# A change to a kernel

A Trainium2 kernel in raw Bass. Each change is traced through the code before it is run; then its result is given, and at the end why.

## The inputs

From the reference program:

~~~python
kernel_name = 'mk_recurrent_d1_jaxref_r8_b316b1'
~~~

The reference program's inputs, by name, type and shape:

~~~text
L0_attn_u: float32 [4, 256, 256]
L0_attn_W_in: float32 [1156, 256]
L0_attn_W_conv: float32 [640, 1, 4]
L0_attn_b_conv: float32 [640]
L0_attn_dt_bias: float32 [4]
L0_attn_A_log: float32 [4]
L0_attn_D: float32 [4]
L0_attn_norm_w: float32 [512]
L0_attn_W_out: float32 [256, 512]
L0_ffn_wg: float32 [256, 8]
L0_ffn_fc1_w: float32 [8, 256, 1024]
L0_ffn_fc1_b: float32 [8, 1024]
L0_ffn_fc2_w: float32 [8, 1024, 256]
L0_ffn_fc2_b: float32 [8, 256]
~~~

## The kernel

This version passes the check below. Parts that the changes do not touch are left out, as marked.

~~~python
from contextlib import ExitStack
import concourse.bass as bass
from concourse import mybir
F32 = mybir.dt.float32
BF16 = mybir.dt.bfloat16
I32 = mybir.dt.int32
U32 = mybir.dt.uint32
ALU = mybir.AluOpType
ACT = mybir.ActivationFunctionType
AX_X = mybir.AxisListType.X
P = 128
TAPS = 4
EPS = 1e-5
DROPPED = float(1 << 20)
def layer(nc, x, w_in_t, w_small, head_params, channel_params, w_out_t,
          fc1_w, fc1_b, fc2_w, fc2_b, out):
    TOKENS, DM = x.shape
    KD = DM // P
    TILES = TOKENS // P
    HEADS = head_params.shape[1] // 3
    DI = w_out_t.shape[0]
    HT = DI // P
    STATE = (w_in_t.shape[1] - 2 * DI - HEADS) // 2
    EXPERTS, _, HIDDEN = fc1_w.shape
    FT = HIDDEN // P
    CHOICES = 2
    CAP = CHOICES * TOKENS // EXPERTS
    SLOTS = EXPERTS * CAP
    CH = CAP // P
    REC = DM + 2
    SPAN = 512
    SPANS = TOKENS // SPAN
    TPS = SPAN // P
    SEQ = 256
    NSMALL = HEADS + EXPERTS
    CTILES = HT + 1
    assert HT == HEADS and STATE == 64 and CH == 2 and KD == 2
    slots_dram = nc.dram_tensor("expert_slots", [SLOTS, REC], F32).ap()
    moe_dram = nc.dram_tensor("moe_rows", [CHOICES * TOKENS, DM], F32).ap()
    with ExitStack() as ctx:
        def sb(name, shape, dt=F32):
            return ctx.enter_context(nc.sbuf_tensor(name, shape, dt))
        def sem(name):
            return ctx.enter_context(nc.semaphore(name))
        bank = [ctx.enter_context(nc.psum_tensor(f"bank{i}", [P, 512], F32)) for i in range(8)]
        x_sb = sb("x_sb", [P, TILES, DM])
# ... lines 47 to 52 left out
        wout = sb("wout", [P, HT, DM])
        zs = sb("zs", [P, HT, TOKENS])
        xc = sb("xc", [P, HT, TOKENS])
        bc = sb("bc", [P, TOKENS])
        c_low = sb("c_low", [STATE, TOKENS])
        conv = sb("conv", [P, 2, SPAN])
        ident = sb("ident", [P, P])
        later = sb("later", [P, P])
        upto = sb("upto", [P, P])
        ones = sb("ones", [P, STATE])
# ... lines 63 to 79 left out
        slot_i = sb("slot_i", [P, CHOICES * TILES], I32)
        dtw = sb("dtw", [P, 10, TILES, HEADS])
        a_exp = sb("a_exp", [P, HEADS])
# ... lines 83 to 99 stand in the diff
        b1 = sb("b1", [P, 2, FT])
        b2 = sb("b2", [P, 2, DM])
        slots = sb("slots", [P, 2, CH, REC])
# ... lines 103 to 112 stand in the diff
        wout_loaded = sem("wout_loaded")
        zeros_ready = sem("zeros_ready")
# ... lines 115 to 130 left out
        gates_ready = sem("gates_ready")
        scattered = [sem(f"scattered{i}") for i in range(4)]
# ... lines 133 to 138 stand in the diff
        c_moved = [sem(f"c_moved{i}") for i in range(SPANS)]
# ... lines 140 to 164 stand in the diff
        bias_loaded = [sem(f"bias_loaded{u}") for u in range(2)]
        slots_loaded = [sem(f"slots_loaded{u}") for u in range(2)]
        slots_t_psum = sem("slots_t_psum")
        slots_t_ready = sem("slots_t_ready")
        fc1_psum = sem("fc1_psum")
# ... lines 170 to 178 stand in the diff
        moe_loaded = [[sem(f"moe_loaded{k}{i}") for i in range(4)] for k in range(CHOICES)]
# ... lines 180 to 186 stand in the diff
        slots_v = slots_dram.rearrange("(e h p) r -> e p h r", p=P, h=CH)
        win_v = w_in_t.rearrange("(k p) c -> p k c", p=P)
# ... lines 189 to 196 stand in the diff
            return heads[:, 2 * HEADS + h:2 * HEADS + h + 1]
        def tap(c, j):
            return chan[:, c * TAPS + j:c * TAPS + j + 1]
        def conv_bias(c):
# ... lines 201 to 213 stand in the diff
            return next(j for j, (_, m, nn) in enumerate(XBC) if (m, nn) == (c, n)) + 1
        block = ctx.enter_context(nc.Block())
        @block.sync
        def _(sp):
# ... lines 218 to 223 left out
            sp.wait_ge(zeros_ready, 1)
            for i in range(SLOTS // (4 * P)):
                dst = slots_dram[i * 4 * P:(i + 1) * 4 * P, :].rearrange("(p r) c -> p (r c)", p=P)
                sp.dma_start(dst, zeros[:, :]).then_inc(dram_cleared, 16)
            for i in range(CHOICES * TOKENS // (4 * P)):
                dst = moe_dram[i * 4 * P:(i + 1) * 4 * P, :].rearrange("(p r) c -> p (r c)", p=P)
# ... lines 230 to 245 stand in the diff
                sp.wait_ge(conv_read, convolved(HT, n))
                span = slice(n * SPAN, (n + 1) * SPAN)
                sp.dma_start(c_low[:, span], bc[STATE:2 * STATE, span]).then_inc(c_moved[n], 16)
                if n == 0:
                    load_weights(1, 1)
            for s in scattered:
# ... lines 252 to 278 stand in the diff
            def step(ins):
                done[0] += 1
                return ins.then_inc(pool_steps, 1)
# ... lines 282 to 309 left out
            pool.wait_ge(gates_ready, CHOICES)
            pool.wait_ge(slots_known, 1)
            pool.wait_ge(dram_cleared, 16 * (SLOTS + CHOICES * TOKENS) // (4 * P))
            for q in range(CHOICES * TILES):
                k, t = divmod(q, TILES)
                nc.gpsimd.indirect_dma_start(
# ... lines 316 to 331 stand in the diff
                        out=moe_dram,
                        out_offset=bass.IndirectOffsetOnAxis(ap=row_i[:, u, h:h + 1].bitcast(U32), axis=0),
# ... lines 334 to 344 stand in the diff
            act.dma_start(heads[:, :], head_params[0:1, :].to_broadcast([P, 3 * HEADS])).then_inc(small_loaded, 16)
            act.dma_start(chan[:, :], channel_params).then_inc(small_loaded, 16)
# ... lines 347 to 366 left out
            for i, (kind, m, n) in enumerate(PROJ):
                src = bank[PROJ_BANKS[i % 4]]
# ... lines 369 to 371 left out
                else:
# ... lines 373 to 376 left out
                    nc.scalar.activation(conv[:, j % 2, :], src[:, :], ACT.Copy, scale=tap(m, TAPS - 1)
                                         ).then_inc(tap_ready, 1)
                    j += 1
            conv_silu(j - 2)
            conv_silu(j - 1)
# ... lines 382 to 439 stand in the diff
            for i in range(4):
                t = slice(2 * i, 2 * i + 2)
                act.wait_ge(moe_summed, i + 1)
                nc.scalar.activation(moe[:, 1, t, :], moe[:, 0, t, :], ACT.Silu).then_inc(moe_silu, 1)
        @block.vector
        def _(dve):
            chained = [0]
            def link(ins):
                chained[0] += 1
                ins.then_inc(dve_steps, 1)
                dve.wait_ge(dve_steps, chained[0])
            def step(ins):
                chained[0] += 1
                ins.then_inc(dve_steps, 1)
# ... lines 454 to 521 left out
            V.scalar_tensor_tensor(a_dt[:, :, :], dt_sb[:, :, :], -1.0,
                                   a_exp[:, :].unsqueeze(1).to_broadcast([P, TILES, HEADS]),
                                   ALU.mult, ALU.mult).then_inc(a_dt_ready, 1)
# ... lines 525 to 527 left out
            link(V.tensor_tensor(place[:, 1, :, :], places, place[:, 0, :, :], ALU.add))
            link(V.tensor_tensor(place[:, 2, :, :], place[:, 1, :, :], slot0[:, :, :], ALU.add))
# ... lines 530 to 631 stand in the diff
                t = slice(2 * i, 2 * i + 2)
                V.tensor_tensor(moe[:, 0, t, :], moe[:, 0, t, :], moe[:, 1, t, :], ALU.add).then_inc(moe_summed, 1)
            dve.wait_ge(dve_steps, chained[0])
            add_choices(0)
            for i in range(4):
                t = slice(2 * i, 2 * i + 2)
# ... lines 638 to 645 stand in the diff
            pe.wait_ge(masks_ready, 8)
            for t in range(TILES):
# ... lines 648 to 650 left out
                for k in range(KD):
                    last = T.transpose(bank[t % 2][:, k * P:(k + 1) * P], rec[:, 0, t, k * P:(k + 1) * P], ident[:, :])
                last.then_inc(xn_t_psum, 1)
            pe.wait_ge(small_loaded, 48)
            for t in range(TILES):
                pe.wait_ge(xn_t_ready, t + 1)
                for k in range(KD):
                    last = T.matmul(bank[3][:, t * NSMALL:(t + 1) * NSMALL], xn_t[:, k, t * P:(t + 1) * P],
                                    wsmall[:, k, :], start=(k == 0), stop=(k == KD - 1))
            last.then_inc(small_psum, 1)
            def place_products():
# ... lines 662 to 666 left out
                for n in range(q - 1):
                    dst = bank[2][:, (n + 1) * EXPERTS:q * EXPERTS].rearrange("p (q e) -> p q e", e=EXPERTS)
                    last = T.matmul(dst, ones16[:, :],
                                    hot[:, n, :].unsqueeze(1).to_broadcast([P, q - 1 - n, EXPERTS]),
                                    start=False, stop=(n == q - 2))
# ... lines 672 to 678 stand in the diff
                    if before == "z":
                        pe.wait_ge(z_ready, i - 3)
                    else:
                        pe.wait_ge(conv_ready, convolved(mm, nn))
                c = col0(kind, m)
                for k in range(KD):
                    last = T.matmul(bank[PROJ_BANKS[i % 4]][:, :], win[:, k, c:c + P], xn_t[:, k, n * SPAN:(n + 1) * SPAN],
                                    start=(k == 0), stop=(k == KD - 1))
                last.then_inc(proj_psum, 1)
            pe.wait_ge(a_dt_ready, 1)
# ... lines 689 to 808 stand in the diff
    from concourse.bass_utils import run_bass_kernel_spmd
# ... lines 810 to 837 left out
~~~

## The check

Each version is built for the chip and then run in the instruction-level simulator with its race detector on. The run must end, and the outputs must be finite and agree with the reference within bounds. A version can fail by a data race, a semaphore race, a deadlock, NaN or inf, wrong values, a read of memory that it has not written, or a refusal by the build. The simulator fills memory that was never written with NaN and refuses most reads of bytes that still belong to an earlier tile.

## Change 1, to the kernel above

~~~diff
--- before.py
+++ after.py
@@ -83,17 +83,20 @@
         a_dt = sb("a_dt", [P, TILES, HEADS])
         dt_sb = sb("dt_sb", [P, TILES, HEADS])
         decay = sb("decay", [P, TILES, HEADS])
-        steps = sb("steps", [P, 2, HEADS, P])
-        seg = sb("seg", [P, 2, HEADS, P])
-        cb = sb("cb", [P, 2, P])
-        xs = sb("xs", [P, 2, HEADS, P])
+        a_upto = sb("a_upto", [P, HEADS, P])
+        x_chunk = sb("x_chunk", [P, HT, P])
+        bc_chunk = sb("bc_chunk", [P, P])
+        mix = sb("mix", [P, HEADS, P])
+        cb = sb("cb", [P, P])
+        xs = sb("xs", [P, HEADS, P])
         xd = sb("xd", [P, HEADS, P])
         b_tok = sb("b_tok", [P, STATE])
         state = sb("state", [STATE, HEADS, P])
         c_dec = sb("c_dec", [STATE, HEADS, P])
-        g = sb("g", [P, 2, HT, P])
-        gsq = sb("gsq", [P, 2, HT, P])
-        s_out = sb("s_out", [P, TILES, DM])
+        g = sb("g", [P, HT, P])
+        gsq = sb("gsq", [P, HT, P])
+        gsum = sb("gsum", [P, P])
+        s_out = sb("s_out", [P, TILES, DM + 1])
         rms = sb("rms", [P, 4, TILES])
         w1 = sb("w1", [P, 2, KD, HIDDEN])
         w2 = sb("w2", [P, 2, FT, DM])
@@ -103,10 +106,11 @@
         slots_t = sb("slots_t", [P, 2, KD, CAP])
         hid = sb("hid", [P, FT, CAP])
         eo = sb("eo", [P, 2, CH, DM])
-        row_t = sb("row_t", [P, 2, CH])
+        gate = sb("gate", [P, 2, CH])
+        row_t = sb("row_t", [P, CH])
         row_i = sb("row_i", [P, 2, CH], I32)
-        moe = zs[:, :, :].rearrange("p a (t c) -> p (a t) c", c=DM)
-        moe = moe.rearrange("p (k t) c -> p k t c", k=CHOICES)
+        result = sb("result", [P, 2, 2, DM])
+        moe = w1[:, :, :, :].rearrange("p u k f -> p u (k f)").rearrange("p u (t c) -> p u t c", c=DM)
         x_loaded = [sem(f"x_loaded{i}") for i in range(2)]
         small_loaded = sem("small_loaded")
         win_loaded = [sem(f"win_loaded{i}") for i in range(2)]
@@ -133,6 +137,7 @@
         proj_psum = sem("proj_psum")
         proj_read = sem("proj_read")
         tap_ready = sem("tap_ready")
+        conv_steps = sem("conv_steps")
         conv_ready = sem("conv_ready")
         conv_read = sem("conv_read")
         z_ready = sem("z_ready")
@@ -140,25 +145,28 @@
         a_dt_ready = sem("a_dt_ready")
         decay_psum = sem("decay_psum")
         decay_ready = sem("decay_ready")
-        steps_ready = sem("steps_ready")
+        a_upto_ready = sem("a_upto_ready")
+        chunk_staged = sem("chunk_staged")
         wout_scaled = sem("wout_scaled")
         xt_psum = sem("xt_psum")
         xs_ready = sem("xs_ready")
+        xd_ready = sem("xd_ready")
+        cb_psum = sem("cb_psum")
+        cb_ready = sem("cb_ready")
         seg_psum = sem("seg_psum")
         seg_ready = sem("seg_ready")
-        cb_psum = sem("cb_psum")
-        cb_ready = sem("cb_ready")
         mix_ready = sem("mix_ready")
-        b_tok_psum = sem("b_tok_psum")
+        last_in_psum = sem("last_in_psum")
         b_tok_ready = sem("b_tok_ready")
-        cdec_psum = sem("cdec_psum")
         cexp_ready = sem("cexp_ready")
         cdec_ready = sem("cdec_ready")
         state_psum = sem("state_psum")
         state_ready = sem("state_ready")
         y_psum = sem("y_psum")
+        y_read = sem("y_read")
         g_ready = sem("g_ready")
         gsq_ready = sem("gsq_ready")
+        gsum_ready = sem("gsum_ready")
         s_psum = sem("s_psum")
         s_ready = sem("s_ready")
         w_loaded = [[sem(f"w{j}_loaded{u}") for u in range(2)] for j in (1, 2)]
@@ -170,9 +178,8 @@
         hid_ready = sem("hid_ready")
         fc2_psum = sem("fc2_psum")
         fc2_read = sem("fc2_read")
-        rows_step = sem("rows_step")
-        xd_ready = sem("xd_ready")
-        y_read = sem("y_read")
+        row_step = sem("row_step")
+        slot_info = sem("slot_info")
         eo_ready = sem("eo_ready")
         eo_free = sem("eo_free")
         rows_scattered = [[sem(f"rows_scattered{u}{h}") for h in range(CH)] for u in range(2)]
@@ -180,7 +187,7 @@
         moe_summed = sem("moe_summed")
         moe_silu = sem("moe_silu")
         out_ready = sem("out_ready")
-        stored = sem("stored")
+        stored = [sem(f"stored{i}") for i in range(2)]
         x_v = x.rearrange("(t p) d -> p t d", p=P)
         out_v = out.rearrange("(t p) d -> p t d", p=P)
         moe_v = moe_dram.rearrange("(k t p) d -> p k t d", p=P, k=CHOICES)
@@ -189,8 +196,8 @@
         w1_v = fc1_w.rearrange("e (k p) f -> e p k f", p=P)
         w2_v = fc2_w.rearrange("e (f p) d -> e p f d", p=P)
         HALF = TILES // 2
-        EPI = 2
-        LAST = EXPERTS // EPI - 1
+        STEPS = EXPERTS
+        assert STEPS == TILES
         dt_bias = heads[:, 0:HEADS]
         a_log = heads[:, HEADS:2 * HEADS]
         def d_skip(h):
@@ -201,13 +208,13 @@
             return chan[:, CTILES * TAPS + c:CTILES * TAPS + c + 1]
         def norm_w(h):
             return chan[:, CTILES * TAPS + CTILES + h:CTILES * TAPS + CTILES + h + 1]
-        PROJ = [("z", m, n) for m in range(HT) for n in range(SPANS)]
+        PROJ = [("z", m, n) for n in range(SPANS) for m in range(HT)]
         PROJ += [("xbc", m, n) for n in range(SPANS) for m in [HT] + list(range(HT))]
         PROJ_BANKS = [4, 5, 6, 7]
-        FC1_BANKS = [1, 2, 3]
-        FC2_BANKS = [4, 5]
+        PLACES_AT = 4
+        XBC = [(i, m, n) for i, (kind, m, n) in enumerate(PROJ) if kind == "xbc"]
+        TRANSPOSED, FC1_BANKS, FC2_BANKS, SEG, CB_THEN_Y, OUT_THEN_STATE = 0, [1, 2], [3, 4], 5, 6, 7
         NB1 = len(FC1_BANKS)
-        XBC = [(i, m, n) for i, (kind, m, n) in enumerate(PROJ) if kind == "xbc"]
         def col0(kind, m):
             return m * P if kind == "z" else DI + m * P
         def convolved(c, n):
@@ -230,16 +237,16 @@
                 sp.dma_start(dst, zeros[:, 0:4 * DM]).then_inc(dram_cleared, 16)
             sp.dma_start(wout[:, :, :], w_out_t.rearrange("(h p) d -> p h d", p=P)).then_inc(wout_loaded, 16)
             def load_weights(e, u):
-                sp.dma_start(w1[:, u, :, :], w1_v[bass.ds(e, 1)].rearrange("e p k f -> (e p) k f")
+                sp.dma_start(w1[:, u, :, :], w1_v[e:e + 1].rearrange("e p k f -> (e p) k f")
                              ).then_inc(w_loaded[0][u], 16)
-                sp.dma_start(w2[:, u, :, :], w2_v[bass.ds(e, 1)].rearrange("e p f d -> (e p) f d")
+                sp.dma_start(w2[:, u, :, :], w2_v[e:e + 1].rearrange("e p f d -> (e p) f d")
                              ).then_inc(w_loaded[1][u], 16)
-                sp.dma_start(b1[:, u, :], fc1_b[bass.ds(e, 1)].rearrange("e p f -> (e p) f")
+                sp.dma_start(b1[:, u, :], fc1_b[e:e + 1].rearrange("e p f -> (e p) f")
                              ).then_inc(bias_loaded[u], 16)
-                sp.dma_start(b2[:, u, :], fc2_b[bass.ds(e, 1)].to_broadcast([P, DM])
+                sp.dma_start(b2[:, u, :], fc2_b[e:e + 1].to_broadcast([P, DM])
                              ).then_inc(bias_loaded[u], 16)
             def load_slots(e, u):
-                sp.dma_start(slots[:, u, :, :], slots_v[bass.ds(e, 1)].rearrange("e p h r -> (e p) h r")
+                sp.dma_start(slots[:, u, :, :], slots_v[e:e + 1].rearrange("e p h r -> (e p) h r")
                              ).then_inc(slots_loaded[u], 16)
             load_weights(0, 0)
             for n in range(SPANS):
@@ -252,27 +259,25 @@
                 sp.wait_ge(s, 16 * CHOICES * TILES // 4)
             load_slots(0, 0)
             load_slots(1, 1)
-            def refill(e, u):
-                sp.wait_ge(fc2_psum, (e - 1) * CH)
-                sp.wait_ge(eo_ready, (e - 1) * CH)
-                load_weights(e, u)
-                load_slots(e, u)
-            with sp.Fori(1, LAST) as i:
-                for u in range(EPI):
-                    refill(i * EPI + u, u)
-            for u in range(EPI):
-                refill(LAST * EPI + u, u)
-            for u in range(EPI):
+            for e in range(STEPS - 2):
+                sp.wait_ge(slots_t_psum, e + 1)
+                sp.wait_ge(slot_info, e + 1)
+                load_slots(e + 2, e % 2)
+                sp.wait_ge(fc2_psum, (e + 1) * CH)
+                sp.wait_ge(fc2_read, CH + (e + 1) * CH)
+                load_weights(e + 2, e % 2)
+            for u in range(2):
                 for h in range(CH):
-                    sp.wait_ge(rows_scattered[u][h], 16 * (LAST + 1))
+                    sp.wait_ge(rows_scattered[u][h], 16 * STEPS // 2)
             for i in range(4):
                 t = slice(2 * i, 2 * i + 2)
                 sp.dma_start(moe[:, 0, t, :], moe_v[:, 0, t, :]).then_inc(moe_loaded[0][i], 16)
             for i in range(4):
                 t = slice(2 * i, 2 * i + 2)
                 sp.wait_ge(out_ready, i + 1)
-                sp.dma_start(out_v[:, t, :], s_out[:, t, :]).then_inc(stored, 16)
-            sp.wait_ge(stored, 16 * 4)
+                sp.dma_start(out_v[:, t, :], result[:, i % 2, :, :]).then_inc(stored[i % 2], 16)
+            for s in stored:
+                sp.wait_ge(s, 32)
         @block.gpsimd
         def _(pool):
             done = [0]
@@ -316,16 +321,24 @@
                     out=slots_dram, out_offset=bass.IndirectOffsetOnAxis(ap=slot_i[:, q:q + 1].bitcast(U32), axis=0),
                     in_=rec[:, k, t, :], in_offset=None, bounds_check=SLOTS - 1, oob_is_err=False,
                 ).then_inc(scattered[q % 4], 16)
+            def stage(n):
+                now = slice(n * P, (n + 1) * P)
+                if n % TPS == 0:
+                    pool.wait_ge(conv_read, (n // TPS + 1) * CTILES)
+                if n >= 1:
+                    pool.wait_ge(last_in_psum, n)
+                nc.gpsimd.tensor_copy(x_chunk[:, :, :], xc[:, :, now]).then_inc(chunk_staged, 1)
+                nc.gpsimd.tensor_copy(bc_chunk[:, :], bc[:, now]).then_inc(chunk_staged, 1)
+                nc.gpsimd.tensor_tensor(
+                    a_upto[:, :, :], a_dt[:, n, :].unsqueeze(2).to_broadcast([P, HEADS, P]),
+                    upto[:, :].unsqueeze(1).to_broadcast([P, HEADS, P]), ALU.mult).then_inc(a_upto_ready, 1)
             pool.wait_ge(a_dt_ready, 1)
-            for c in range(TILES):
-                if c >= 2:
-                    pool.wait_ge(seg_psum, c - 1)
-                if c >= 3:
-                    pool.wait_ge(cdec_psum, (c - 1) // 2)
-                nc.gpsimd.tensor_tensor(
-                    steps[:, c % 2, :, :], a_dt[:, c, :].unsqueeze(2).to_broadcast([P, HEADS, P]),
-                    upto[:, :].unsqueeze(1).to_broadcast([P, HEADS, P]), ALU.mult).then_inc(steps_ready, 1)
-            def scatter_rows(e, u):
+            pool.sem_inc(eo_free, 2)
+            stage(0)
+            for e in range(STEPS):
+                if e + 1 < STEPS:
+                    stage(e + 1)
+                u = e % 2
                 for h in range(CH):
                     pool.wait_ge(eo_ready, e * CH + h + 1)
                     nc.gpsimd.indirect_dma_start(
@@ -334,11 +347,8 @@
                         in_=eo[:, u, h, :], in_offset=None, bounds_check=CHOICES * TOKENS - 1,
                         oob_is_err=False).then_inc(rows_scattered[u][h], 16)
                 for h in range(CH):
-                    pool.wait_ge(rows_scattered[u][h], 16 * (e // EPI + 1))
+                    pool.wait_ge(rows_scattered[u][h], 16 * (e // 2 + 1))
                 pool.sem_inc(eo_free, 1)
-            pool.sem_inc(eo_free, EPI)
-            for e in range(EXPERTS):
-                scatter_rows(e, e % EPI)
         @block.scalar
         def _(act):
             act.dma_start(wsmall[:, :, :], w_small.rearrange("(k p) c -> p k c", p=P)).then_inc(small_loaded, 16)
@@ -382,58 +392,44 @@
             act.wait_ge(decay_psum, 1)
             nc.scalar.activation(decay[:, :, :], bank[2][:, 0:TILES * HEADS].rearrange("p (t h) -> p t h", h=HEADS),
                                  ACT.Exp).then_inc(decay_ready, 1)
-            def ssd_inputs(c):
-                act.wait_ge(seg_psum, c + 1)
-                if c >= 2:
-                    act.wait_ge(y_psum, c - 1)
-                nc.scalar.activation(seg[:, c % 2, :, :], bank[2][:, :].rearrange("p (h l) -> p h l", h=HEADS),
+            def act_step(n, pair, u, first=False):
+                act.wait_ge(bias_loaded[u], (pair + 1) * 32)
+                for f in range(FT):
+                    act.wait_ge(fc1_psum, n * FT + f + 1)
+                    nc.scalar.activation(hid[:, f, :], bank[FC1_BANKS[f % NB1]][:, 0:CAP], ACT.Gelu,
+                                         bias=b1[:, u, f:f + 1]).then_inc(hid_ready, 1)
+                    if f == 2 and not first:
+                        act_square(n - 1)
+                if not first:
+                    act_store(n - 1)
+                act.wait_ge(seg_psum, n + 1)
+                nc.scalar.activation(mix[:, :, :], bank[SEG][:, :].rearrange("p (h l) -> p h l", h=HEADS),
                                      ACT.Exp).then_inc(seg_ready, 1)
-                if c % 2 == 0:
-                    act.wait_ge(b_tok_psum, c // 2 + 1)
-                    nc.scalar.copy(b_tok[:, :], bank[7][:, 0:STATE]).then_inc(b_tok_ready, 1)
+                act.wait_ge(last_in_psum, n + 1)
+                low = bank[OUT_THEN_STATE][0:STATE, :].rearrange("p (h l) -> p h l", h=HEADS)
+                if u == 0:
+                    nc.scalar.copy(b_tok[:, :], bank[OUT_THEN_STATE][:, 0:STATE]).then_inc(b_tok_ready, 1)
+                    act.wait_ge(state_psum, pair + 1)
+                    nc.scalar.copy(state[:, :, :], low).then_inc(state_ready, 1)
                 else:
-                    act.wait_ge(cdec_psum, c // 2 + 1)
-                    if c >= 3:
-                        act.wait_ge(y_psum, c - 1)
-                    nc.scalar.activation(c_dec[:, :, :], bank[4][0:STATE, :].rearrange("p (h l) -> p h l", h=HEADS),
-                                         ACT.Exp).then_inc(cexp_ready, 1)
-            def ssd_state(c):
-                act.wait_ge(state_psum, c // 2 + 1)
-                nc.scalar.copy(state[:, :, :], bank[7][0:STATE, :].rearrange("p (h l) -> p h l", h=HEADS)
-                               ).then_inc(state_ready, 1)
-            def ssd_outputs(c):
-                act.wait_ge(g_ready, c + 1)
-                if c >= 2:
-                    act.wait_ge(s_psum, c - 1)
-                nc.scalar.square(gsq[:, c % 2, :, :], g[:, c % 2, :, :]).then_inc(gsq_ready, 1)
-            def ssd_store(c):
-                act.wait_ge(s_psum, c + 1)
-                last = nc.scalar.copy(s_out[:, c, :], bank[5][:, 0:DM])
-                last.then_inc(s_ready, 1)
-            ssd_inputs(0)
-            for c in range(TILES):
-                if c + 1 < TILES:
-                    ssd_inputs(c + 1)
-                if c % 2 == 0:
-                    ssd_state(c)
-                if c >= 1:
-                    ssd_store(c - 1)
-                ssd_outputs(c)
-            ssd_store(TILES - 1)
-            def gelus(e, i, u):
-                act.wait_ge(bias_loaded[u], (i + 1) * 32)
-                for f in range(FT):
-                    act.wait_ge(fc1_psum, e * FT + f + 1)
-                    nc.scalar.activation(hid[:, f, :], bank[FC1_BANKS[f % 3]][:, 0:CAP], ACT.Gelu,
-                                         bias=b1[:, u, f:f + 1]).then_inc(hid_ready, 1)
-            with act.Fori(0, LAST) as i:
-                for u in range(EPI):
-                    gelus(i * EPI + u, i, u)
-            for u in range(EPI):
-                gelus(LAST * EPI + u, LAST, u)
-            for u in range(EPI):
+                    nc.scalar.activation(c_dec[:, :, :], low, ACT.Exp).then_inc(cexp_ready, 1)
+            def act_square(n):
+                act.wait_ge(g_ready, n + 1)
+                nc.scalar.square(gsq[:, :, :], g[:, :, :]).then_inc(gsq_ready, 1)
+            def act_store(n):
+                act.wait_ge(s_psum, n + 1)
+                nc.scalar.copy(s_out[:, bass.ds(n, 1), :].rearrange("p a c -> p (a c)"),
+                               bank[OUT_THEN_STATE][:, 0:DM + 1]).then_inc(s_ready, 1)
+            act_step(0, 0, 0, first=True)
+            with act.Fori(0, STEPS // 2 - 1) as i:
+                act_step(i * 2 + 1, i, 1)
+                act_step(i * 2 + 2, i + 1, 0)
+            act_step(STEPS - 1, STEPS // 2 - 1, 1)
+            act_square(STEPS - 1)
+            act_store(STEPS - 1)
+            for u in range(2):
                 for h in range(CH):
-                    act.wait_ge(rows_scattered[u][h], 16 * (LAST + 1))
+                    act.wait_ge(rows_scattered[u][h], 16 * STEPS // 2)
             for i in range(4):
                 t = slice(2 * i, 2 * i + 2)
                 act.dma_start(moe[:, 1, t, :], moe_v[:, 1, t, :]).then_inc(moe_loaded[1][i], 16)
@@ -530,102 +526,100 @@
             link(V.tensor_tensor(place[:, 0, :, :], place[:, 2, :, :], hot[:, :, :], ALU.mult))
             link(V.tensor_reduce(slot_f[:, :], place[:, 0, :, :], AX_X, ALU.add))
             V.tensor_copy(slot_i[:, :], slot_f[:, :]).then_inc(slots_known, 1)
-            for j, (i, m, n) in enumerate(XBC):
-                src = bank[PROJ_BANKS[i % 4]][:, :].rearrange("p (b l) -> p b l", l=SEQ)
-                acc = conv[:, j % 2, :].rearrange("p (b l) -> p b l", l=SEQ)
-                dve.wait_ge(tap_ready, j + 1)
+            for j0 in range(0, len(XBC), 2):
                 for d in range(1, TAPS):
-                    ins = V.scalar_tensor_tensor(acc[:, :, d:], src[:, :, 0:SEQ - d], tap(m, TAPS - 1 - d),
-                                                 acc[:, :, d:], ALU.mult, ALU.add)
-                    if d < TAPS - 1:
-                        link(ins)
-                ins.then_inc(conv_ready, 1)
+                    for j in (j0, j0 + 1):
+                        i, m, n = XBC[j]
+                        src = bank[PROJ_BANKS[i % 4]][:, :].rearrange("p (b l) -> p b l", l=SEQ)
+                        acc = conv[:, j % 2, :].rearrange("p (b l) -> p b l", l=SEQ)
+                        if d == 1:
+                            dve.wait_ge(tap_ready, j + 1)
+                        else:
+                            dve.wait_ge(conv_steps, 2 * (d - 2) + 2 * j0 + j - j0 + 1)
+                        ins = V.scalar_tensor_tensor(acc[:, :, d:], src[:, :, 0:SEQ - d], tap(m, TAPS - 1 - d),
+                                                     acc[:, :, d:], ALU.mult, ALU.add)
+                        ins.then_inc(conv_steps if d < TAPS - 1 else conv_ready, 1)
             dve.wait_ge(wout_loaded, 16)
             for h in range(HT):
                 V.tensor_scalar(wout[:, h, :], wout[:, h, :], norm_w(h), None, ALU.mult).then_inc(wout_scaled, 1)
             dve.wait_ge(decay_ready, 1)
             link(V.tensor_tensor(decay[:, :, :], decay[:, :, :], dt_sb[:, :, :], ALU.mult))
             dve.wait_ge(z_ready, HT * SPANS)
-            def ssd_inputs(c):
-                b = c % 2
-                x_tok = bank[0][:, :].rearrange("p (h l) -> p h l", h=HEADS)
-                dve.wait_ge(xt_psum, c + 1)
-                if c >= 2:
-                    dve.wait_ge(y_psum, c - 1)
-                V.tensor_tensor(xs[:, b, :, :], x_tok, dt_sb[:, c, :].unsqueeze(2).to_broadcast([P, HEADS, P]),
-                                ALU.mult).then_inc(xs_ready, 1)
-                if b == 0:
-                    if c >= 2:
-                        dve.wait_ge(state_psum, c // 2)
-                    V.tensor_tensor(xd[:, :, :], x_tok, decay[:, c, :].unsqueeze(2).to_broadcast([P, HEADS, P]),
-                                    ALU.mult).then_inc(xd_ready, 1)
-                dve.wait_ge(cb_psum, c + 1)
-                V.tensor_tensor(cb[:, b, :], bank[1][:, 0:P], upto[:, :], ALU.mult).then_inc(cb_ready, 1)
-                dve.wait_ge(cb_ready, c + 1)
-                dve.wait_ge(seg_ready, c + 1)
-                V.tensor_tensor(seg[:, b, :, :], seg[:, b, :, :], cb[:, b, :].unsqueeze(1).to_broadcast([P, HEADS, P]),
+            def dve_step(n, pair, u, first=False, last=False):
+                now = bass.ds(n * P, P)
+                if not first:
+                    sum_squares(n - 1)
+                x_tok = bank[TRANSPOSED][:, :].rearrange("p (h l) -> p h l", h=HEADS)
+                def per_step(a):
+                    return a[:, bass.ds(n, 1), :].rearrange("p a h -> p (a h)").unsqueeze(2).to_broadcast([P, HEADS, P])
+                dve.wait_ge(xt_psum, n + 1)
+                V.tensor_tensor(xs[:, :, :], x_tok, per_step(dt_sb), ALU.mult).then_inc(xs_ready, 1)
+                if u == 0:
+                    V.tensor_tensor(xd[:, :, :], x_tok, per_step(decay), ALU.mult).then_inc(xd_ready, 1)
+                dve.wait_ge(cb_psum, n + 1)
+                V.tensor_tensor(cb[:, :], bank[CB_THEN_Y][:, 0:P], upto[:, :], ALU.mult).then_inc(cb_ready, 1)
+                dve.wait_ge(cb_ready, n + 1)
+                dve.wait_ge(seg_ready, n + 1)
+                V.tensor_tensor(mix[:, :, :], mix[:, :, :], cb[:, :].unsqueeze(1).to_broadcast([P, HEADS, P]),
                                 ALU.mult).then_inc(mix_ready, 1)
-                if b == 1:
-                    dve.wait_ge(c_moved[c // TPS], 16)
-                    dve.wait_ge(cexp_ready, c // 2 + 1)
-                    now = c_low[:, c * P:(c + 1) * P]
+                if u == 1:
+                    dve.wait_ge(cexp_ready, pair + 1)
                     V.tensor_tensor(c_dec[:, :, :], c_dec[:, :, :],
-                                    now.unsqueeze(1).to_broadcast([STATE, HEADS, P]), ALU.mult).then_inc(cdec_ready, 1)
-            def ssd_outputs(c):
-                dve.wait_ge(y_psum, c + 1)
-                if c >= 2:
-                    dve.wait_ge(s_psum, c - 1)
-                now = slice(c * P, (c + 1) * P)
-                for h in range(HT):
-                    V.scalar_tensor_tensor(g[:, c % 2, h, :], xc[:, h, now], d_skip(h), bank[3][:, h * P:(h + 1) * P],
-                                           ALU.mult, ALU.add).then_inc(y_read, 1)
-                dve.wait_ge(y_read, HT * (c + 1))
-                V.tensor_tensor(g[:, c % 2, :, :], g[:, c % 2, :, :], zs[:, :, now], ALU.mult).then_inc(g_ready, 1)
-            ssd_inputs(0)
-            for c in range(TILES):
-                if c + 1 < TILES:
-                    ssd_inputs(c + 1)
-                ssd_outputs(c)
-            def slots_to_sbuf(e, u):
-                dve.wait_ge(slots_t_psum, e + 1)
-                V.tensor_copy(slots_t[:, u, :, :], bank[0][:, :].rearrange("p (k s) -> p k s", k=KD)
-                              ).then_inc(slots_t_ready, 1)
-            def expert_rows(e, i, u, follow):
-                if follow:
-                    slots_to_sbuf(e + 1, 1 - u)
-                dve.wait_ge(slots_loaded[u], (i + 1) * 16)
-                dve.wait_ge(eo_free, e + 1)
-                V.tensor_scalar(row_t[:, u, :], slots[:, u, :, DM + 1], 0.0, DROPPED, ALU.is_equal, ALU.mult
-                                ).then_inc(rows_step, 1)
-                dve.wait_ge(rows_step, e + 1)
-                V.scalar_tensor_tensor(row_i[:, u, :], slots[:, u, :, DM + 1], -1.0, row_t[:, u, :],
-                                       ALU.add, ALU.add)
-                dve.wait_ge(bias_loaded[u], (i + 1) * 32)
+                                    c_low[:, now].unsqueeze(1).to_broadcast([STATE, HEADS, P]), ALU.mult
+                                    ).then_inc(cdec_ready, 1)
+                if not last:
+                    dve_slots(n + 1, pair + u, 1 - u)
                 for h in range(CH):
-                    dve.wait_ge(fc2_psum, e * CH + h + 1)
+                    dve.wait_ge(fc2_psum, n * CH + h + 1)
                     V.tensor_tensor(eo[:, u, h, :], bank[FC2_BANKS[h]][:, 0:DM], b2[:, u, :], ALU.add
                                     ).then_inc(fc2_read, 1)
-                    dve.wait_ge(fc2_read, CH + e * CH + h + 1)
-                    V.tensor_scalar(eo[:, u, h, :], eo[:, u, h, :], slots[:, u, h, DM:DM + 1], None, ALU.mult
+                    dve.wait_ge(fc2_read, CH + n * CH + h + 1)
+                    V.tensor_scalar(eo[:, u, h, :], eo[:, u, h, :], gate[:, u, h:h + 1], None, ALU.mult
                                     ).then_inc(eo_ready, 1)
-            slots_to_sbuf(0, 0)
-            dve.wait_ge(s_psum, TILES)
+                dve.wait_ge(y_psum, n + 1)
+                for h in range(HT):
+                    V.scalar_tensor_tensor(g[:, h, :], xc[:, h, now], d_skip(h), bank[CB_THEN_Y][:, h * P:(h + 1) * P],
+                                           ALU.mult, ALU.add).then_inc(y_read, 1)
+                dve.wait_ge(y_read, n * HT + HT)
+                V.tensor_tensor(g[:, :, :], g[:, :, :], zs[:, :, now], ALU.mult).then_inc(g_ready, 1)
+            def sum_squares(n):
+                dve.wait_ge(gsq_ready, n + 1)
+                V.tensor_reduce(gsum[:, :], gsq[:, :, :].rearrange("p h l -> p l h"), AX_X, ALU.add
+                                ).then_inc(gsum_ready, 1)
+            def dve_slots(e, pair, u):
+                dve.wait_ge(slots_t_psum, e + 1)
+                V.tensor_copy(slots_t[:, u, :, :], bank[TRANSPOSED][:, :].rearrange("p (k s) -> p k s", k=KD)
+                              ).then_inc(slots_t_ready, 1)
+                dve.wait_ge(slots_loaded[u], (pair + 1) * 16)
+                dve.wait_ge(eo_free, e + 1)
+                V.tensor_copy(gate[:, u, :], slots[:, u, :, DM])
+                V.tensor_scalar(row_t[:, :], slots[:, u, :, DM + 1], 0.0, DROPPED, ALU.is_equal, ALU.mult
+                                ).then_inc(row_step, 1)
+                dve.wait_ge(row_step, e + 1)
+                V.scalar_tensor_tensor(row_i[:, u, :], slots[:, u, :, DM + 1], -1.0, row_t[:, :],
+                                       ALU.add, ALU.add).then_inc(slot_info, 1)
+            dve_slots(0, 0, 0)
+            dve.wait_ge(bias_loaded[0], 32)
+            dve.wait_ge(bias_loaded[1], 32)
+            dve_step(0, 0, 0, first=True)
+            with dve.Fori(0, STEPS // 2 - 1) as i:
+                for u in (1, 0):
+                    dve.wait_ge(bias_loaded[u], (i + 2 - u) * 32)
+                    dve_step(i * 2 + 2 - u, i + 1 - u, u)
+            dve.wait_ge(bias_loaded[1], STEPS // 2 * 32)
+            dve_step(STEPS - 1, STEPS // 2 - 1, 1, last=True)
+            sum_squares(STEPS - 1)
+            dve.wait_ge(s_ready, TILES)
             ms, y_, t_ = rms[:, 0, :], rms[:, 1, :], rms[:, 2, :]
-            link(V.tensor_scalar(ms, bank[6][:, 0:TILES], 1.0 / DI, EPS, ALU.mult, ALU.add))
+            link(V.tensor_scalar(ms, s_out[:, :, DM], 1.0 / DI, EPS, ALU.mult, ALU.add))
             link(V.tensor_scalar(y_.bitcast(U32), ms.bitcast(U32), 1, None, ALU.logical_shift_right))
             link(V.tensor_scalar(y_.bitcast(I32), y_.bitcast(I32), -1.0, float(0x5F3759DF), ALU.mult, ALU.add))
             for _ in range(4):
                 link(V.tensor_tensor(t_, y_, y_, ALU.mult))
                 link(V.scalar_tensor_tensor(t_, t_, -0.5, ms, ALU.mult, ALU.mult))
                 link(V.scalar_tensor_tensor(y_, t_, 1.5, y_, ALU.add, ALU.mult))
-            dve.wait_ge(s_ready, TILES)
             for t in range(TILES):
-                step(V.tensor_scalar(s_out[:, t, :], s_out[:, t, :], rms[:, 1, t:t + 1], None, ALU.mult))
-            with dve.Fori(0, LAST) as i:
-                for u in range(EPI):
-                    expert_rows(i * EPI + u, i, u, True)
-            for u in range(EPI):
-                expert_rows(LAST * EPI + u, LAST, u, u + 1 < EPI)
+                step(V.tensor_scalar(s_out[:, t, 0:DM], s_out[:, t, 0:DM], rms[:, 1, t:t + 1], None, ALU.mult))
             def add_choices(i):
                 for k in range(CHOICES):
                     dve.wait_ge(moe_loaded[k][i], 16)
@@ -638,8 +632,11 @@
                 if i + 1 < 4:
                     add_choices(i + 1)
                 dve.wait_ge(moe_silu, i + 1)
-                link(V.tensor_tensor(s_out[:, t, :], s_out[:, t, :], moe[:, 1, t, :], ALU.mult))
-                V.tensor_tensor(s_out[:, t, :], s_out[:, t, :], x_sb[:, t, :], ALU.add).then_inc(out_ready, 1)
+                res = result[:, i % 2, :, :]
+                if i >= 2:
+                    dve.wait_ge(stored[i % 2], 16)
+                link(V.tensor_tensor(res, s_out[:, t, 0:DM], moe[:, 1, t, :], ALU.mult))
+                V.tensor_tensor(res, res, x_sb[:, t, :], ALU.add).then_inc(out_ready, 1)
         @block.tensor
         def _(pe):
             T = nc.tensor
@@ -672,7 +669,7 @@
                 last.then_inc(place_psum, 1)
             for i, (kind, m, n) in enumerate(PROJ):
                 pe.wait_ge(win_loaded[0 if kind == "z" else 1], 16)
-                if i == HT * SPANS:
+                if i == PLACES_AT:
                     place_products()
                 if i >= 4:
                     before, mm, nn = PROJ[i - 4]
@@ -689,120 +686,110 @@
             pe.wait_ge(slots_known, 1)
             T.matmul(bank[2][:, 0:TILES * HEADS], later[:, :], a_dt[:, :, :].rearrange("p t h -> p (t h)"),
                      start=True, stop=True).then_inc(decay_psum, 1)
-            def ssd_inputs(c):
-                b = c % 2
-                now = slice(c * P, (c + 1) * P)
-                if c % TPS == 0:
-                    pe.wait_ge(conv_read, (c // TPS + 1) * CTILES)
-                    pe.wait_ge(c_moved[c // TPS], 16)
-                if c >= 1:
-                    pe.wait_ge(xs_ready, c)
-                    pe.wait_ge(xd_ready, (c + 1) // 2)
-                for h in range(HT):
-                    last = T.transpose(bank[0][:, h * P:(h + 1) * P], xc[:, h, now], ident[:, :])
-                last.then_inc(xt_psum, 1)
-                if c >= 1:
-                    pe.wait_ge(cb_ready, c)
-                T.matmul(bank[1][:, 0:P], bc[0:STATE, now], c_low[:, now], start=True, stop=True).then_inc(cb_psum, 1)
-                pe.wait_ge(steps_ready, c + 1)
-                if c == 0:
-                    pe.wait_ge(decay_ready, 1)
-                else:
-                    pe.wait_ge(seg_ready, c)
-                step_row = steps[:, b, :, :].rearrange("p h l -> p (h l)")
-                T.matmul(bank[2][:, :], later[:, :], step_row, start=True, stop=True).then_inc(seg_psum, 1)
-                if b == 0:
-                    if c >= 2:
-                        pe.wait_ge(state_ready, c // 2)
-                    T.transpose(bank[7][:, 0:P], bc[:, now], ident[:, :]).then_inc(b_tok_psum, 1)
-                else:
-                    if c >= 3:
-                        pe.wait_ge(cexp_ready, c // 2)
-                    T.matmul(bank[4][0:STATE, :], ones[:, :], step_row, start=True, stop=True).then_inc(cdec_psum, 1)
-            def ssd_state(c):
-                pe.wait_ge(xd_ready, c // 2 + 1)
-                pe.wait_ge(b_tok_ready, c // 2 + 1)
-                T.matmul(bank[7][0:STATE, :], b_tok[:, :], xd[:, :, :].rearrange("p h l -> p (h l)"),
-                         start=True, stop=True).then_inc(state_psum, 1)
-            def ssd_y(c):
-                b = c % 2
-                pe.wait_ge(xs_ready, c + 1)
-                pe.wait_ge(mix_ready, c + 1)
-                if b == 1:
-                    pe.wait_ge(state_ready, c // 2 + 1)
-                    pe.wait_ge(cdec_ready, c // 2 + 1)
-                if c >= 1:
-                    pe.wait_ge(y_read, HT * c)
-                for h in range(HEADS):
-                    dst = bank[3][:, h * P:(h + 1) * P]
-                    last = T.matmul(dst, xs[:, b, h, :], seg[:, b, h, :], start=True, stop=(b == 0))
-                    if b == 1:
-                        last = T.matmul(dst, state[:, h, :], c_dec[:, h, :], start=False, stop=True)
-                last.then_inc(y_psum, 1)
-            def out_proj(c):
-                b = c % 2
-                if c == 0:
-                    pe.wait_ge(wout_scaled, HT)
-                else:
-                    pe.wait_ge(s_ready, c)
-                pe.wait_ge(g_ready, c + 1)
-                for h in range(HT):
-                    T.matmul(bank[5][:, 0:DM], g[:, b, h, :], wout[:, h, :], start=(h == 0), stop=(h == HT - 1))
-                pe.wait_ge(gsq_ready, c + 1)
-                for h in range(HT):
-                    last = T.matmul(bank[6][:, c:c + 1], gsq[:, b, h, :], ones[:, 0:1], start=(h == 0), stop=(h == HT - 1))
-                last.then_inc(s_psum, 1)
-            ssd_inputs(0)
-            for c in range(TILES):
-                if c + 1 < TILES:
-                    ssd_inputs(c + 1)
-                if c % 2 == 0:
-                    ssd_state(c)
-                ssd_y(c)
-                if c >= 1:
-                    out_proj(c - 1)
-            out_proj(TILES - 1)
-            def slots_transposed(e, i, u):
-                pe.wait_ge(slots_loaded[u], (i + 1) * 16)
+            def slots_transposed(e, pair, u):
+                pe.wait_ge(slots_loaded[u], (pair + 1) * 16)
                 for k in range(KD):
                     for h in range(CH):
-                        last = T.transpose(bank[0][:, k * CAP + h * P:k * CAP + (h + 1) * P],
+                        last = T.transpose(bank[TRANSPOSED][:, k * CAP + h * P:k * CAP + (h + 1) * P],
                                            slots[:, u, h, k * P:(k + 1) * P], ident[:, :])
                 last.then_inc(slots_t_psum, 1)
-            def fc1(e, i, u):
-                pe.wait_ge(slots_t_ready, e + 1)
-                pe.wait_ge(w_loaded[0][u], (i + 1) * 16)
+            def fc1(n, pair, u):
+                pe.wait_ge(slots_t_ready, n + 1)
+                pe.wait_ge(w_loaded[0][u], (pair + 1) * 16)
                 for f in range(FT):
-                    pe.wait_ge(hid_ready, e * FT + f + 1)
+                    pe.wait_ge(hid_ready, n * FT + f + 1)
                     for k in range(KD):
                         last = T.matmul(bank[FC1_BANKS[f % NB1]][:, 0:CAP], w1[:, u, k, f * P:(f + 1) * P],
                                         slots_t[:, u, k, :], start=(k == 0), stop=(k == KD - 1))
                     last.then_inc(fc1_psum, 1)
-            def fc2(e, i, u):
-                pe.wait_ge(w_loaded[1][u], (i + 1) * 16)
-                for h in range(CH):
-                    pe.wait_ge(fc2_read, e * CH + h + 1)
-                    for f in range(FT):
-                        if h == 0:
-                            pe.wait_ge(hid_ready, NB1 + e * FT + f + 1)
-                        last = T.matmul(bank[FC2_BANKS[h]][:, 0:DM], hid[:, f, h * P:(h + 1) * P], w2[:, u, f, :],
-                                        start=(f == 0), stop=(f == FT - 1))
-                    last.then_inc(fc2_psum, 1)
-            def expert(e, i, u, follow):
-                fc1(e, i, u)
-                if follow:
-                    slots_transposed(e + 1, i + u, 1 - u)
-                fc2(e, i, u)
+            def fc2(n, u, h):
+                pe.wait_ge(fc2_read, n * CH + h + 1)
+                for f in range(FT):
+                    if h == 0:
+                        pe.wait_ge(hid_ready, n * FT + NB1 + f + 1)
+                    last = T.matmul(bank[FC2_BANKS[h]][:, 0:DM], hid[:, f, h * P:(h + 1) * P], w2[:, u, f, :],
+                                    start=(f == 0), stop=(f == FT - 1))
+                last.then_inc(fc2_psum, 1)
+            def out_proj(n):
+                dst = bank[OUT_THEN_STATE]
+                pe.wait_ge(g_ready, n + 1)
+                for h in range(HT):
+                    T.matmul(dst[:, 0:DM], g[:, h, :], wout[:, h, :], start=(h == 0), stop=(h == HT - 1))
+                pe.wait_ge(gsum_ready, n + 1)
+                T.matmul(dst[:, DM:DM + 1], gsum[:, :], ones[:, 0:1], start=True, stop=True).then_inc(s_psum, 1)
+            def chunk_inputs(n, pair, u, first):
+                now = bass.ds(n * P, P)
+                pe.wait_ge(chunk_staged, n * 2 + 2)
+                pe.wait_ge(slots_t_ready, n + 1)
+                for h in range(HT):
+                    last = T.transpose(bank[TRANSPOSED][:, h * P:(h + 1) * P], x_chunk[:, h, :], ident[:, :])
+                last.then_inc(xt_psum, 1)
+                if not first:
+                    pe.wait_ge(y_read, n * HT)
+                T.matmul(bank[CB_THEN_Y][:, 0:P], bc_chunk[0:STATE, :], c_low[:, now],
+                         start=True, stop=True).then_inc(cb_psum, 1)
+                pe.wait_ge(a_upto_ready, n + 1)
+                if not first:
+                    pe.wait_ge(seg_ready, n)
+                steps = a_upto[:, :, :].rearrange("p h l -> p (h l)")
+                T.matmul(bank[SEG][:, :], later[:, :], steps, start=True, stop=True).then_inc(seg_psum, 1)
+                if not first:
+                    pe.wait_ge(s_ready, n)
+                if u == 0:
+                    T.transpose(bank[OUT_THEN_STATE][:, 0:P], bc_chunk[:, :], ident[:, :]).then_inc(last_in_psum, 1)
+                else:
+                    T.matmul(bank[OUT_THEN_STATE][0:STATE, :], ones[:, :], steps,
+                             start=True, stop=True).then_inc(last_in_psum, 1)
+            def chunk_state(pair):
+                pe.wait_ge(xd_ready, pair + 1)
+                pe.wait_ge(b_tok_ready, pair + 1)
+                T.matmul(bank[OUT_THEN_STATE][0:STATE, :], b_tok[:, :], xd[:, :, :].rearrange("p h l -> p (h l)"),
+                         start=True, stop=True).then_inc(state_psum, 1)
+            def chunk_y(n, pair, u):
+                pe.wait_ge(xs_ready, n + 1)
+                pe.wait_ge(mix_ready, n + 1)
+                if u == 1:
+                    pe.wait_ge(state_ready, pair + 1)
+                    pe.wait_ge(cdec_ready, pair + 1)
+                for h in range(HEADS):
+                    dst = bank[CB_THEN_Y][:, h * P:(h + 1) * P]
+                    last = T.matmul(dst, xs[:, h, :], mix[:, h, :], start=True, stop=(u == 0))
+                    if u == 1:
+                        last = T.matmul(dst, state[:, h, :], c_dec[:, h, :], start=False, stop=True)
+                last.then_inc(y_psum, 1)
+            def pe_step(n, pair, u, first=False, last=False):
+                fc1(n, pair, u)
+                if not first:
+                    out_proj(n - 1)
+                chunk_inputs(n, pair, u, first)
+                pe.wait_ge(xs_ready, n + 1)
+                if u == 0:
+                    pe.wait_ge(xd_ready, pair + 1)
+                if not last:
+                    slots_transposed(n + 1, pair + u, 1 - u)
+                pe.wait_ge(w_loaded[1][u], (pair + 1) * 16)
+                fc2(n, u, 0)
+                if u == 0:
+                    chunk_state(pair)
+                fc2(n, u, 1)
+                if u == 1:
+                    pe.wait_ge(cexp_ready, pair + 1)
+                chunk_y(n, pair, u)
             slots_transposed(0, 0, 0)
-            pe.wait_ge(y_read, HT * TILES)
-            pe.wait_ge(s_ready, TILES)
+            pe.wait_ge(conv_ready, len(XBC))
+            pe.wait_ge(z_ready, HT * SPANS)
+            pe.wait_ge(decay_ready, 1)
+            for n in range(SPANS):
+                pe.wait_ge(c_moved[n], 16)
+            pe.wait_ge(wout_scaled, HT)
             pe.sem_inc(hid_ready, NB1)
             pe.sem_inc(fc2_read, CH)
-            with pe.Fori(0, LAST) as i:
-                for u in range(EPI):
-                    expert(i * EPI + u, i, u, True)
-            for u in range(EPI):
-                expert(LAST * EPI + u, LAST, u, u + 1 < EPI)
+            pe_step(0, 0, 0, first=True)
+            with pe.Fori(0, STEPS // 2 - 1) as i:
+                pe_step(i * 2 + 1, i, 1)
+                pe_step(i * 2 + 2, i + 1, 0)
+            pe_step(STEPS - 1, STEPS // 2 - 1, 1, last=True)
+            out_proj(STEPS - 1)
 def kernel(**inputs):
     import numpy as np
     import concourse.bacc as bacc
~~~

### Trace

1. Hunks in order.
- Buffers: `steps`, `seg`, `cb`, `xs`, `g`, `gsq` lose their second slot (`a_upto` and `mix` replace the first two). New: `x_chunk`, `bc_chunk`, `gsum`, `gate`, `result`. `s_out` gains a column; `moe` now aliases `w1`, not `zs`.
- Semaphores: `conv_steps`, `a_upto_ready`, `chunk_staged`, `last_in_psum`, `gsum_ready`, `row_step`, `slot_info`, two `stored`.
- z projections run span by span, places at i=4; banks: 0 transposes, 1-2 fc1, 3-4 fc2, 5 seg, 6 cb then y, 7 out then state.
- SP refill is unrolled. Pool stages chunks between scatters. ACT, DVE and PE fuse the scan with the experts in `Fori` loops. The convolution is interleaved in pairs; the tail stores through `result`.

2. Sizes. Four heads of 128 fill a bank, so HT=4. The fours in the tail give TILES=8, thus SPANS=2 and STEPS=8. `moe` needs KD*HIDDEN = 8*256, so HIDDEN=1024 and FT=8. SBUF: halving saves about 12 KiB per partition; `x_chunk`, `bc_chunk`, `gsum`, `result` add about 7. Space shrinks.

3. Convolution. XBC has 10 entries, five pairs. `conv_steps` gets 4 per pair, so 2*j0 stand before a pair. For j0=0, d=2 waits 1 and 2, d=3 waits 3 and 4; for j0=8, d=2 waits 17 and 18. Each equals its own producer. Does the pair stall ACT? DVE needs taps j0 and j0+1; ACT must silu j0-2 and j0-1 first, which are the completed previous pair. The exact silu line is left out, but two `conv` slots and the trailing `conv_silu(j - 2)` fit. PE's projection waits are for four entries back, so no cycle closes.

4. `PLACES_AT = 4`. PE now waits for the routing before z projection 4. `place_products` writes bank 2; projections use 4-7. Its waits are left out. The printed DVE code reaches the places before any `tap_ready` or `z_ready` wait, so no cycle is visible.

5. Entry to the fused loop. Before bank 4-7 reuse PE waits `conv_ready` 10 and `z_ready` 8; bank 2 is freed by `decay_ready`; bank 3's logits were consumed before `slots_known` and `a_dt_ready`. Bank 0, written by `slots_transposed(0, 0, 0)`, was last read before `xn_t_ready`, which PE waited on.

6. Bank 0 cycle. PE writes slots(0); chunk transposes wait `slots_t_ready` n+1; slots(n+1) waits `xs_ready` n+1 and, at u=0, `xd_ready` pair+1. For n=1 only xs is read. Every overwrite has its reader ahead of it.

7. Bank 7, the most crowded: out(n-1), ACT reads, `s_ready` n, then b_tok or decay, then state. At u=0, does anything hold `out_proj(n-1)` until ACT has copied `state`? PE does not wait `state_ready` in that step. But `fc1(n)` runs first and its f=7 waits `hid_ready` n*8+8, with 2 seeded, so gelu 5 of step n has finished. ACT issues that gelu after `nc.scalar.copy(state[:, :, :], low)`, and its queue is strict FIFO. At u=1 PE waits `cexp_ready` explicitly.

8. Start flags in bank 7: columns 0:256 accumulate and finish before column 256 is started. The Trainium skill's PSUM page says the start clears bits, not data, over the bank; the finished columns stay readable. Bank 6's y groups likewise finish head by head, the u=1 pair consecutively.

9. Banks 5 and 6. Segment n waits `seg_ready` n. cb(n) waits `y_read` n*4; y(n) waits `mix_ready`, which DVE issues after reading cb.

10. fc1 banks, NB1=2: f waits ACT count n*8+f-1, exactly the reader two back, and 8 is even. `hid` overwriting is held because `fc1_psum` n follows fc2(n-1) on PE, whose matmuls complete in order. fc2 bank h waits DVE count (n-1)*2+h+1, its previous reader.

11. Single-slot buffers. `xs`, `mix`, `xd`: their writers wait `xt_psum` or `seg_psum` of n, issued after chunk_y(n-1). `g`: DVE has waited `gsq_ready` n and `y_psum` n+1, the latter after out_proj(n-1). `gsq`: ACT waits `g_ready` n+1, which DVE posts after sum_squares(n-1). `gsum`: rewritten only after `y_psum` n+1, behind PE's read. `state`, `c_dec`, `b_tok`: writers follow `state_psum` or `last_in_psum`.

12. Staging. stage(n) waits `last_in_psum` n, the last PE read of x_chunk, bc_chunk and a_upto in step n-1. PE waits `chunk_staged` 2n+2 and `a_upto_ready` n+1. Pool waits `conv_read` 5, then 10 at n=4, so DVE's read of `xc` is ordered through `y_psum`. DVE lost its `c_moved` wait; `cexp_ready` comes from ACT behind PE's c_low waits, so that order holds. Pool touches SBUF only.

13. Slots and gates. SP reloads slots after `slots_t_psum` and `slot_info`. The gate copy has no increment, yet it precedes row_t on DVE, and row_i waits `row_step` before posting `slot_info`. Gate is read after a DVE wait on a later own increment. `eo_free`: dve_slots(n+1) needs 2+n, scatters 0..n-1; it covers row_i[1-u], and eo[u] of n-2 was covered a step earlier. Middle case n=3: needs 5, scatters 0-2. Pool's scatter 2 follows stage(3), which needs only chunk_inputs(2).

14. Weights. SP waits fc2_psum 2(e+1) and fc2_read 2+2(e+1): w1, w2, b1 and b2 all read. Biases: n=2i+1 waits (i+1)*32, n=2i+2 waits (i+2)*32, the last 128. Pair indices in dve_slots and slots_transposed agree: u=0 gives pair, u=1 gives pair+1.

15. Deadlock walk, n=1. PE fc1(1) f=5 needs gelu 3, behind act_square(0), which needs `g_ready` 1. DVE step 0 supplies that after chunk_y(0), issued before fc1(1). sum_squares(0), gsum, out_proj(0), act_store(0), then `s_ready` 1 lets chunk_inputs finish. Step 7 skips the follow-on slots on both engines; out_proj(7), act_square(7), act_store(7) and sum_squares(7) match.

16. Tail. moe loads wait rows_scattered 64 on all four, past the last w1 read. `s_out[:, :, DM]` is read after `s_ready` 8. `result` slot reuse waits `stored[i % 2]` 16; the second DMA there needs out_ready i+1, so the 16 is unambiguous. Numerically, summing squares over h then partitions equals the old sum.

17. Operand forms: `bass.ds` slices on DVE, PE and ACT compute operands are new, with partitions fixed and element-aligned offsets. Whether the builder takes every rearranged dynamic view is the residual doubt; the left-out lines of `place_products` are another. The riskiest access is out_proj(n-1) over state in bank 7, closed by `pe.wait_ge(hid_ready, n * FT + f + 1)`. No fault was found; the forecast is a pass.

Verdict before the run: it passes the check (chance of passing: 84 in 100).

### Result

The version passed the check.

## Why change 1 passed

A near version failed with a data race:

~~~text
RaceCondition: Single-core race (core 0)
WRITE(zs) without proper synchronization with prior op READ(zs) which is DVE instruction #251, but this WRITE is only synchronized with DVE instructions through #246. The current op is SDMA packets on HWDGE queue of SP (qSPDynamicHW) engines 0,1,2,3,4,5,6,7,8,9,10,11,12,13,14,15 (#56 on engine 0).
Prior Instruction I-1125 : DVE TensorTensor wait:S[y_read]>=32 out=[dt.float32@g_set:[[512, 128], [1, 512]]] in=[dt.float32@g_set:[[512, 128], [1, 512]], dt.float32@zs_set+896:[[4096, 128], [1024, 4], [1, 128]]] op=AluOpType.mult  update:S[g_ready]++1
[cut]
~~~

From that version to this one (the hunks that bear on the fault; 2 others are left out):

~~~diff
--- before.py
+++ after.py
@@ -111,6 +111,5 @@
         row_i = sb("row_i", [P, 2, CH], I32)
         result = sb("result", [P, 2, 2, DM])
-        moe = zs[:, :, :].rearrange("p a (t c) -> p (a t) c", c=DM)
-        moe = moe.rearrange("p (k t) c -> p k t c", k=CHOICES)
+        moe = w1[:, :, :, :].rearrange("p u k f -> p u (k f)").rearrange("p u (t c) -> p u t c", c=DM)
         x_loaded = [sem(f"x_loaded{i}") for i in range(2)]
         small_loaded = sem("small_loaded")
~~~

The place most easily broken is the tail, where SP's first loads into `moe` reuse a buffer that the fused loop also uses. With `moe` on `w1`, the last readers are PE's fc1 matmuls of experts 6 and 7. Both loaders (SP for choice 0, ACT for choice 1) wait `rows_scattered[u][h]` at 16 * 8 // 2 = 64 on all four semaphores. Each such scatter follows `eo_ready`, which follows `fc2_psum`, which follows the `hid_ready` counts that follow fc1. So every read of `w1` precedes the load.

The near version put `moe` on `zs`. Its message names the pair: an SP DMA write to `zs` against DVE's read in the gating multiply that posts `g_ready`, at offset 896, the last chunk (7 * 128). DVE issues that multiply after the last `eo_ready`, so the scatter wait orders SP only behind DVE #246, not #251: #251 is the gating multiply, and four `y_read` instructions lie between. The rule, from the message and the code: a DMA into a reused buffer whose last reader is another engine's compute needs a wait that follows that last reader. Two hunks between the near version and this one are not printed, and no run shows the alias change alone.

On a chip. No chip run of this version is shown, and a pass in the simulator leaves that open.

The trace in hindsight. The forecast was right. Step 16 decided it: "moe loads wait rows_scattered 64 on all four, past the last w1 read", though it left the chain through `eo_ready`, `fc2_psum` and `hid_ready` unwritten. Step 17 ranked bank 7 riskiest; the near version broke at the `moe` alias instead. One number in step 2 is off: the halved buffers save 10.5 KiB (five at 2 KiB and `cb` at 0.5), not 12, and space still shrinks. Steps 3 and 4 rested partly on left-out lines (the silu waits, `place_products`); the pass settles these in the simulator, along with the builder's acceptance of the `bass.ds` views on compute operands.

To carry over. When a tail buffer aliases one used by a fused loop, find the aliased buffer's last reader in each engine's issue order and check that the wait before the DMA follows that reader, not merely the loop's other output.
